# A change to a kernel

A Trainium2 kernel in Tile for eight cores. Each change is traced through the code before it is run; then its result is given, and at the end why.

## The inputs

From the reference program:

~~~python
kernel_name = 'mk_conv_attn_hybrid_d2_conv_nchw256_r4_436eb7'
~~~

The reference program's inputs, by name, type and shape, before any split over the cores:

~~~text
x: bfloat16 [16, 64, 16, 16]
L0_conv_W1: bfloat16 [64, 64]
L0_conv_b1: bfloat16 [64]
L0_conv_Wl: bfloat16 [9, 256, 128]
L0_conv_bl: bfloat16 [9, 128]
L0_conv_Wr: bfloat16 [9, 256, 128]
L0_conv_Wf: bfloat16 [128, 256]
L0_conv_bf: bfloat16 [256]
L0_conv_W2: bfloat16 [64, 64]
L0_conv_b2: bfloat16 [64]
L1_attn_W_in: bfloat16 [64, 256]
L1_attn_b_in: bfloat16 [256]
L1_attn_W_conv: bfloat16 [128, 128]
L1_attn_b_conv: bfloat16 [128]
L1_attn_A_log: bfloat16 [128, 16]
L1_attn_W_bc: bfloat16 [128, 32]
L1_attn_b_bc: bfloat16 [32]
L1_attn_W_dt: bfloat16 [128, 128]
L1_attn_b_dt: bfloat16 [128]
L1_attn_W_out: bfloat16 [128, 64]
L1_attn_b_out: bfloat16 [64]
L1_ffn_Wr: bfloat16 [64, 8]
L1_ffn_br: bfloat16 [8]
L1_ffn_ln_g: bfloat16 [8, 64]
L1_ffn_ln_b: bfloat16 [8, 64]
L1_ffn_W1: bfloat16 [8, 64, 256]
L1_ffn_b1: bfloat16 [8, 256]
L1_ffn_W2: bfloat16 [8, 256, 64]
L1_ffn_b2: bfloat16 [8, 64]
~~~

## The kernel

This version passes the check below.

~~~python
import contextlib
import ml_dtypes
import numpy as np
import concourse.bass as bass
import concourse.tile as tile
from concourse import mybir
F = mybir.ActivationFunctionType
A = mybir.AluOpType
BF = mybir.dt.bfloat16
F32 = mybir.dt.float32
EDGES = [("A", "B"), ("B", "A"), ("A", "C"), ("C", "A"), ("B", "C"), ("C", "B"), ("A", "A"), ("B", "B"), ("C", "C")]
NODES = {"A": (0, 32), "B": (32, 48), "C": (48, 64)}
TYPES = "ABC"
def input_shard_spec():
    return {"x": (("core_a", "core_b", "hbm"), None, None, None)}
def const_tables():
    eye = np.eye(128, dtype=np.float32)
    M = np.zeros((128, 134), np.float32)
    mask = np.zeros((128, 134), np.float32)
    ind9 = np.zeros((128, 128), np.float32)
    for b in range(2):
        M[np.arange(64), 64 * b + np.arange(64)] = 1
        mask[64 * b : 64 * b + 64, 64 * b : 64 * b + 64] = 1
        for ti, t in enumerate(TYPES):
            lo, hi = NODES[t]
            M[lo:hi, 128 + 2 * ti + b] = 1.0 / (hi - lo)
            mask[64 * b : 64 * b + 64, 128 + 2 * ti + b] = 1
            for i, e in enumerate(EDGES):
                if e[1] == t:
                    ind9[i, 64 * b + lo : 64 * b + hi] = 1
    pair = np.kron(np.eye(64), np.full((2, 2), 0.5)).astype(np.float32)
    bd = np.kron(np.eye(2), np.full((64, 64), 1.0 / 64)).astype(np.float32)
    bd0 = np.zeros((128, 128), np.float32)
    bd0[0:64] = 1.0 / 64
    cent = eye - bd
    Ez = np.zeros((128, 248), np.float32)
    Ez[np.arange(128), 120 + np.arange(128) // 16] = 1
    diag8 = np.tile(np.eye(8, dtype=np.float32).reshape(1, 64), (128, 1))
    S = np.zeros((128, 16, 8, 16), np.float32)
    for k in range(128):
        S[k, k // 8, k % 8, :] = 1
    b16 = lambda v: np.ascontiguousarray(v.reshape(128, -1).astype(ml_dtypes.bfloat16))
    raw = lambda v: np.ascontiguousarray(v).view(ml_dtypes.bfloat16)
    t1 = dict(pair=raw(pair), ident=b16(eye), M=b16(M), mask=b16(mask))
    t4 = dict(cent=b16(cent))
    t5 = dict(ind9=b16(ind9))
    t2 = dict(bd=b16(bd), bd0=b16(bd0), Ez=b16(Ez), diag8=b16(diag8))
    t3 = dict(S=b16(S))
    out = []
    for t in (t1, t2, t3, t4, t5):
        pos, cols = {}, 0
        for k, v in t.items():
            pos[k] = (cols, cols + v.shape[1])
            cols += v.shape[1]
        out.append((np.concatenate(list(t.values()), axis=1), pos))
    return out
def kernel(tc, ins, outs):
    nc = tc.nc
    out = outs[0]
    (c1v, c1p), (c2v, c2p), (c3v, c3p), (c4v, _), (c5v, _) = const_tables()
    with (
        tc.sbuf_pool(name="w", bufs=1) as wp,
        tc.sbuf_pool(name="s", bufs=2) as sp,
        tc.sbuf_pool(name="c", bufs=3) as cp,
        tc.sbuf_pool(name="a", bufs=12) as ap_,
        tc.psum_pool(name="big", bufs=3) as pbig,
        tc.psum_pool(name="mm", bufs=2) as pmm,
        tc.psum_pool(name="y", bufs=3) as py,
    ):
        def mm(dt=F32):
            return pmm.tile([128, 512], dt, name="mm")
        def big():
            return pbig.tile([128, 2, 256], F32, name="big")
        def W(shape, name, dt=BF):
            return wp.tile(shape, dt, name=name)
        ordered = contextlib.ExitStack()
        ordered.enter_context(tc.manual_schedule())
        q = nc.sync
        g = nc.gpsimd
        dup = lambda ap, n: ap.unsqueeze(0).broadcast_to([2, *n])
        half = lambda t: t[:]
        x = W([128, 256], "x")
        q.dma_start(out=x[:], in_=ins["x"][:].rearrange("b c h w -> (b c) (h w)"))
        c1 = W(list(c1v.shape), "c1")
        q.dma_start(out=c1[:], in_=nc.inline_tensor(c1v, "const_table_1")[:])
        w1d = W([128, 64], "w1d")
        q.dma_start(out=w1d[:], in_=dup(ins["L0_conv_W1"][:], [64, 64]))
        nc.scalar.preload_act_table_set("natural_log_exp_and_others")
        w1T = W([128, 129], "w1T")
        nc.vector.memset(w1T[64:128, :], 0.0)
        g.dma_start(out=w1T[0:64, 128:129], in_=ins["L0_conv_b1"][:].unsqueeze(1))
        wr = W([128, 9, 2, 128], "wr")
        for t in range(3):
            q.dma_start(out=wr[:, 3 * t : 3 * t + 3], in_=ins["L0_conv_Wr"][3 * t : 3 * t + 3].rearrange("i (p j) h -> p i j h", j=2))
        wl = W([128, 9, 2, 128], "wl")
        for t in range(3):
            q.dma_start(out=wl[:, 3 * t : 3 * t + 3], in_=ins["L0_conv_Wl"][3 * t : 3 * t + 3].rearrange("i (p j) h -> p i j h", j=2))
        w2bd = W([128, 128], "w2bd")
        nc.vector.memset(w2bd[:], 0.0)
        for b in range(2):
            r = slice(64 * b, 64 * b + 64)
            q.dma_start(out=w2bd[r, r], in_=ins["L0_conv_W2"][:])
        cent = W([128, 128], "cent")
        q.dma_start(out=cent[:], in_=nc.inline_tensor(c4v, "const_table_4")[:])
        cent = cent[:]
        wz = W([128, 512], "wz")
        nc.vector.memset(wz[:], 0.0)
        wf = W([128, 256], "wf")
        q.dma_start(out=wf[:], in_=ins["L0_conv_Wf"][:])
        bl = W([9, 128], "bl")
        g.dma_start(out=bl[:], in_=ins["L0_conv_bl"][:])
        ind9 = W([9, 128], "ind9")
        g.dma_start(out=ind9[:], in_=nc.inline_tensor(c5v[0:9], "const_table_5")[:])
        bfr = W([1, 256], "bfr")
        g.dma_start(out=bfr[:], in_=ins["L0_conv_bf"][:].unsqueeze(0))
        b2col = W([128, 1], "b2col")
        g.dma_start(out=b2col[:], in_=dup(ins["L0_conv_b2"][:].unsqueeze(1), [64, 1]))
        ones = W([1, 256], "ones")
        nc.vector.memset(ones[:], 1.0)
        epsb = W([128, 1], "epsb", F32)
        nc.vector.memset(epsb[:], 1e-5)
        vec = W([32, 128], "vec")
        nc.vector.memset(vec[:], 0.0)
        wfu = W([128, 2, 128], "wfu")
        nc.gpsimd.memset(wfu[:], 0.0)
        wing = W([128, 2, 128], "wing")
        nc.vector.memset(wing[:], 0.0)
        R = W([128, 2, 72], "R")
        nc.vector.memset(R[:], 0.0)
        win = W([128, 256], "win")
        q.dma_start(out=win[:], in_=dup(ins["L1_attn_W_in"][:], [64, 256]))
        wconv = W([128, 128], "wconv")
        q.dma_start(out=wconv[:], in_=ins["L1_attn_W_conv"][:])
        c2 = W(list(c2v.shape), "c2")
        q.dma_start(out=c2[:], in_=nc.inline_tensor(c2v, "const_table_2")[:])
        wdt = W([128, 128], "wdt")
        q.dma_start(out=wdt[:], in_=ins["L1_attn_W_dt"][:])
        wbc = W([128, 32], "wbc")
        q.dma_start(out=wbc[:], in_=ins["L1_attn_W_bc"][:])
        lgb = W([16, 64], "lgb")
        q.dma_start(out=lgb[0:8, :], in_=ins["L1_ffn_ln_g"][:])
        q.dma_start(out=lgb[8:16, :], in_=ins["L1_ffn_ln_b"][:])
        w1f = W([64, 8, 256], "w1f")
        q.dma_start(out=w1f[:], in_=ins["L1_ffn_W1"][:].rearrange("e d h -> d e h"))
        b1f = W([8, 256], "b1f")
        q.dma_start(out=b1f[:], in_=ins["L1_ffn_b1"][:])
        wrt = W([64, 8], "wrt")
        q.dma_start(out=wrt[:], in_=ins["L1_ffn_Wr"][:])
        brr = W([1, 8], "brr")
        q.dma_start(out=brr[:], in_=ins["L1_ffn_br"][:].unsqueeze(0))
        wout = W([128, 64], "wout")
        q.dma_start(out=wout[:], in_=ins["L1_attn_W_out"][:])
        woT = W([64, 129], "woT")
        q.dma_start(out=woT[:, 128:129], in_=ins["L1_attn_b_out"][:].unsqueeze(1))
        bo = W([1, 72], "bo")
        q.dma_start(out=bo[:, 0:64], in_=ins["L1_attn_b_out"][:].unsqueeze(0))
        c3 = W(list(c3v.shape), "c3")
        q.dma_start(out=c3[:], in_=nc.inline_tensor(c3v, "const_table_3")[:])
        w2f = W([128, 8, 2, 64], "w2f")
        q.dma_start(out=w2f[:], in_=ins["L1_ffn_W2"][:].rearrange("e (p j) d -> p e j d", j=2))
        b2f = W([8, 64], "b2f")
        q.dma_start(out=b2f[:], in_=ins["L1_ffn_b2"][:])
        g.dma_start(out=vec[0:16, :], in_=ins["L1_attn_A_log"][:].rearrange("(g c) n -> g (c n)", c=8))
        g.dma_start(out=vec[16:18, :], in_=ins["L1_attn_b_in"][:].rearrange("(a b) -> a b", a=2))
        g.dma_start(out=vec[18:19, :], in_=ins["L1_attn_b_conv"][:].unsqueeze(0))
        g.dma_start(out=vec[19:20, :], in_=ins["L1_attn_b_dt"][:].unsqueeze(0))
        g.dma_start(
            out=vec[20:22, :].rearrange("k (c n) -> k c n", n=16),
            in_=ins["L1_attn_b_bc"][:].rearrange("(k n) -> k n", k=2).unsqueeze(1).broadcast_to([2, 8, 16]),
        )
        part1 = lambda k: c1[:, c1p[k][0] : c1p[k][1]]
        part2 = lambda k: c2[:, c2p[k][0] : c2p[k][1]]
        pair = part1("pair").bitcast(F32)
        ident, M, mask = part1("ident"), part1("M"), part1("mask")
        bd, bd0, Ez, diag8 = (part2(k) for k in ("bd", "bd0", "Ez", "diag8"))
        S = c3[:].rearrange("p (g m) -> p g m", g=16)
        junk = py.tile([128, 512], F32, name="yp")
        def warm(n, cols=512):
            for _ in range(n):
                nc.tensor.matmul(junk[:, 0:cols], wz[:, 0:128], wz[:, 0:cols], start=True, stop=True)
        warm(5)
        warm(2, 256)
        warm(1, 128)
        st = W([128, 6], "st", F32)
        nc.vector.bn_stats(st[:], x[:])
        mv = W([128, 2], "mv", F32)
        nc.vector.bn_aggr(mv[:], st[:])
        nc.vector.scalar_tensor_tensor(mv[:, 1:2], mv[:, 0:1], mv[:, 0:1], mv[:, 1:2], A.mult, A.add)
        pw1 = mm(BF)
        pg = mm()
        nc.tensor.matmul(pg[:, 0:2], pair, mv[:], start=True, stop=True)
        nc.tensor.transpose(pw1[0:64, 0:128], w1d[:], ident)
        nc.scalar.copy(w1T[0:64, 0:128], pw1[0:64, 0:128])
        pxc = big()
        pxcv = pxc[:, 0, :]
        warm(2, 256)
        pw1b = big()
        nc.tensor.matmul(pw1b[:, 0, 0:134], w1T[:, 0:128], M, start=True, stop=True)
        pb1 = big()
        nc.tensor.matmul(pb1[0:1, 0, 0:134], w1T[:, 128:129], M, start=True, stop=True)
        po = py.tile([128, 512], F32, name="yp")
        warm(3, 256)
        gm = W([128, 2], "gm", F32)
        nc.vector.tensor_copy(gm[:], pg[:, 0:2])
        gv = W([128, 1], "gv", F32)
        nc.vector.scalar_tensor_tensor(gv[:], gm[:, 0:1], gm[:, 0:1], gm[:, 1:2], A.mult, A.subtract)
        gr = W([128, 1], "gr", F32)
        nc.scalar.activation(gr[:], gv[:], F.Ln, bias=epsb[:], scale=-1.0)
        nc.scalar.activation(gr[:], gr[:], F.Exp, scale=-0.5)
        w1bd = W([128, 134], "w1bd")
        nc.vector.tensor_mul(w1bd[:], pw1b[:, 0, 0:134], mask)
        b1row = W([1, 134], "b1row")
        nc.scalar.copy(b1row[:], pb1[0:1, 0, 0:134])
        xn = W([128, 256], "xn")
        nc.vector.tensor_scalar(xn[:], x[:], gm[:, 0:1], gr[:], A.subtract, A.mult)
        xv = xn[:].rearrange("p (f j) -> p j f", j=2)
        hf = W([128, 2, 134], "hf")
        phs = []
        for j in range(2):
            ph = mm()
            nc.tensor.matmul(ph[:, 0:134], xv[:, j, :], w1bd[:], start=True, stop=False)
            nc.tensor.matmul(ph[:, 0:134], ones[:, 0:128], b1row[:], start=False, stop=True)
            (nc.vector.tensor_copy if j == 0 else nc.scalar.copy)(hf[:, j, :], ph[:, 0:134])
        ov = po[:, 0:128].rearrange("p (b n) -> p b n", b=2)
        nc.tensor.matmul(po[:, 0:128], bl[:], ind9[:], start=True, stop=False)
        pf = big()
        nc.tensor.matmul(pf[:, 0, :], ones[:, 0:128], bfr[:], start=True, stop=False)
        for i, (src, dst) in enumerate(EDGES):
            lo, hi = NODES[dst]
            for j in range(2):
                nc.tensor.matmul(
                    ov[:, :, lo:hi], wr[:, i, j, :],
                    hf[:, j, 0:128].rearrange("p (b n) -> p b n", b=2)[:, :, lo:hi],
                    start=False, stop=False,
                )
        for i, (src, dst) in enumerate(EDGES):
            lo, hi = NODES[dst]
            m = 128 + 2 * TYPES.index(src)
            for j in range(2):
                nc.tensor.matmul(
                    ov[:, :, lo:hi], wl[:, i, j, :],
                    hf[:, j, m : m + 2].unsqueeze(2).broadcast_to([128, 2, hi - lo]),
                    start=False, stop=(i == 8 and j == 1),
                )
        pw2 = mm(BF)
        nc.tensor.transpose(pw2[:, 0:128], w2bd[:], ident)
        w2T = W([128, 128], "w2T")
        nc.vector.tensor_copy(w2T[:], pw2[:, 0:128])
        orl = W([128, 128], "orl")
        nc.scalar.activation(orl[:], po[:, 0:128], F.Relu, scale=1.0 / 3)
        pT2 = mm(BF)
        nc.tensor.transpose(pT2[:, 0:128], win[:, 0:128], ident)
        winT = W([128, 128], "winT")
        nc.vector.tensor_copy(winT[:], pT2[:, 0:128])
        nc.tensor.matmul(pf[:, 0, :], orl[:], wf[:], start=False, stop=True)
        pw2c = mm()
        nc.tensor.matmul(pw2c[:, 0:128], w2T[:], cent, start=True, stop=True)
        w2c = W([128, 128], "w2c")
        nc.scalar.copy(w2c[:], pw2c[:, 0:128])
        of = W([128, 256], "of")
        nc.vector.tensor_copy(of[:], pf[:, 0, :])
        b2bc = b2col[:, 0:1].broadcast_to([128, 256])
        nc.tensor.matmul(pxcv, cent, x[:], start=True, stop=False)
        nc.tensor.matmul(pxcv, cent, b2bc, start=False, stop=False)
        nc.tensor.matmul(pxcv, w2c[:], of[:], start=False, stop=True)
        pT = mm(BF)
        nc.tensor.transpose(pT[:, 0:32], vec[:], ident[0:32, 0:32])
        vt = W([128, 32], "vt", F32)
        binb = W([128, 1], "binb")
        nc.vector.tensor_copy(binb[:], pT[:, 16:17])
        nc.vector.tensor_copy(vt[:], pT[:, 0:32])
        pwf = mm()
        nc.tensor.matmul(pwf[:, 0:128], winT[:], wconv[:], start=True, stop=True)
        nc.tensor.matmul(pwf[:, 128:129], wconv[:], binb[:], start=True, stop=True)
        for b in range(2):
            r = slice(64 * b, 64 * b + 64)
            nc.vector.tensor_copy(wfu[r, b, :], pwf[r, 0:128])
            nc.gpsimd.tensor_copy(wing[r, b, :], win[r, 128:256])
        sq = W([128, 256], "sq")
        nc.scalar.activation(sq[:], pxcv, F.Square)
        aneg = W([128, 16], "aneg", F32)
        nc.scalar.activation(aneg[:], vt[:, 0:16], F.Exp)
        xcb = W([128, 256], "xcb")
        nc.vector.tensor_copy(xcb[:], pxcv)
        bfu = W([128, 2], "bfu", F32)
        nc.vector.tensor_add(bfu[:, 0:1], pwf[:, 128:129], vt[:, 18:19])
        nc.vector.tensor_scalar(bfu[:, 1:2], bfu[:, 0:1], -1.0, None, A.mult)
        warm(1)
        pvv = big()
        nc.tensor.matmul(pvv[:, 0, :], bd0, sq[:], start=True, stop=True)
        warm(2)
        pz0 = big()
        nc.tensor.matmul(pz0[:, 0, :], wfu[:, 0, :], xcb[:], start=True, stop=True)
        lr = W([128, 2, 256], "lr", F32)
        nc.scalar.activation(lr[:, 0, :], pvv[:, 0, :], F.Ln, bias=epsb[:])
        nc.scalar.activation(lr[:, 0, :], lr[:, 0, :], F.Exp, scale=-0.5)
        nc.tensor.matmul(pvv[:, 1, :], bd, sq[:], start=True, stop=True)
        tch = W([128, 256], "tch")
        pt = py.tile([128, 512], F32, name="yp")
        nc.tensor.matmul(pt[:, 0:256], ident, x[:], start=True, stop=False)
        nc.tensor.matmul(pt[:, 0:256], ident, b2bc, start=False, stop=False)
        nc.tensor.matmul(pt[:, 0:256], w2bd[:], of[:], start=False, stop=True)
        warm(2)
        xl = W([128, 256], "xl")
        wbr = W([128, 2, 8, 16], "wbr")
        nc.gpsimd.tensor_copy(wbr[:], wbc[:].rearrange("p (k n) -> p k n", k=2).unsqueeze(2).broadcast_to([128, 2, 8, 16]))
        w1a = W([128, 8, 256], "w1a")
        nc.gpsimd.memset(w1a[64:128], 0.0)
        xas = [W([128, 256], f"xa{b}") for b in range(2)]
        for b in range(2):
            nc.gpsimd.memset(xas[b][64:128, :], 0.0)
            nc.gpsimd.memset(xas[b][64:65, :], 1.0)
        nvt = W([128, 32], "nvt", F32)
        xc = W([128, 2, 256], "xc")
        dt = W([128, 2, 256], "dt")
        u = W([128, 2, 256], "u")
        gate = W([128, 2, 256], "gate")
        bcs = [[W([128, 256], f"bc{b}{k}") for k in range(2)] for b in range(2)]
        uss = [W([128, 16, 256], f"us{b}") for b in range(2)]
        wo = W([128, 72], "wo")
        brb = W([128, 8], "brb", F32)
        lgbT = W([64, 16], "lgbT", F32)
        b30 = W([128, 1], "b30", F32)
        def sigmoid(src, nbias, shape, name):
            e = sp.tile(shape, F32, name=name)
            nc.scalar.activation(e[:], src, F.Exp, bias=nbias, scale=-1.0)
            nc.scalar.activation(e[:], e[:], F.Ln, bias=1.0)
            nc.scalar.activation(e[:], e[:], F.Exp, scale=-1.0)
            return e
        def front_a(b):
            if b == 0:
                z = W([128, 256], "z0", F32)
                nc.vector.tensor_mul(z[:], pz0[:, 0, :], lr[:, 0, :])
            else:
                pz = big()
                nc.tensor.matmul(pz[:, 0, :], wfu[:, b, :], xl[:], start=True, stop=True)
                z = pz[:, 0, :]
            e = sigmoid(z[:] if b == 0 else z, bfu[:, 1:2], [128, 256], "sg")
            yield
            nc.vector.scalar_tensor_tensor(xc[:, b, :], z[:] if b == 0 else z, bfu[:, 0:1], e[:], A.add, A.mult)
        def front_b(b):
            pdt, pbc = big(), big()
            nc.tensor.matmul(pdt[:, 0, :], wdt[:], xc[:, b, :], start=True, stop=True)
            if b == 0:
                pdt2 = py.tile([128, 512], F32, name="yp")
                nc.tensor.matmul(pdt2[:, 0:256], wdt[:], xc[:, b, :], start=True, stop=True)
            for k in range(2):
                nc.tensor.matmul(pbc[:, k, :], wbr[:, k].rearrange("p c n -> p (c n)"), xc[:, b, :], start=True, stop=True)
            e2 = sp.tile([128, 256], F32, name="sp")
            nc.scalar.activation(e2[:], pdt[:, 0, :], F.Exp, bias=vt[:, 19:20])
            nc.scalar.activation(e2[:], e2[:], F.Ln, bias=1.0)
            m30 = sp.tile([128, 256], F32, name="m30")
            if b == 0:
                for k in range(2):
                    nc.scalar.activation(bcs[b][k][:], pbc[:, k, :], F.Identity, bias=vt[:, 20 + k : 21 + k])
                nc.scalar.copy(tch[:], pt[:, 0:256])
                nc.vector.tensor_scalar(m30[:], pdt2[:, 0:256], vt[:, 19:20], 30.0, A.add, A.max)
                nc.vector.memset(dt[:, b, 0:1], 1e30)
                nc.vector.tensor_tensor(dt[:, b, 1:256], e2[:, 1:256], m30[:, 1:256], A.min)
                nc.vector.scalar_tensor_tensor(u[:, b, 0:1], e2[:, 0:1], m30[:, 0:1], xc[:, b, 0:1], A.min, A.mult)
                nc.vector.tensor_mul(u[:, b, 1:256], dt[:, b, 1:256], xc[:, b, 1:256])
            else:
                nc.scalar.activation(m30[:], pdt[:, 0, :], F.Relu, bias=b30[:])
                for k in range(2):
                    nc.scalar.activation(bcs[b][k][:], pbc[:, k, :], F.Identity, bias=vt[:, 20 + k : 21 + k])
                yield
                nc.vector.scalar_tensor_tensor(dt[:, b, :], m30[:], 30.0, e2[:], A.add, A.min)
                yield
                nc.vector.tensor_mul(u[:, b, :], dt[:, b, :], xc[:, b, :])
            for gi in range(4 if b == 0 else 0, 16):
                nc.sync.dma_start(out=uss[b][:, gi, :], in_=u[8 * gi : 8 * gi + 8, b, :].unsqueeze(1).broadcast_to([8, 16, 256]))
            if b == 1:
                yield
                nc.vector.memset(dt[:, b, 0:1], 1e30)
        def gates_a():
            pgt = big()
            for b in range(2):
                nc.tensor.matmul(pgt[:, b, :], wing[:, b, :], xl[:], start=True, stop=True)
            e = sigmoid(pgt[:], nvt[:, 17:18], [128, 2, 256], "sgg")
            yield
            nc.vector.scalar_tensor_tensor(gate[:], pgt[:], vt[:, 17:18], e[:], A.add, A.mult)
        def prep_a():
            pl = mm(BF)
            nc.tensor.transpose(pl[0:64, 0:16], lgb[:], ident[0:16, 0:16])
            nc.vector.tensor_scalar(lgbT[:, 0:8], pl[0:64, 0:8], (1.0 + 1e-5) ** -0.5, None, A.mult)
            nc.vector.tensor_copy(lgbT[:, 8:16], pl[0:64, 8:16])
            nc.vector.tensor_scalar(nvt[:], vt[:], -1.0, None, A.mult)
            nc.vector.tensor_scalar(aneg[:], aneg[:], -1.0, None, A.mult)
            nc.vector.tensor_scalar(b30[:], vt[:, 19:20], -30.0, None, A.add)
        def prep_w1(es):
            for e in es:
                nc.vector.tensor_scalar(w1a[0:64, e, :], w1f[:, e, :], lgbT[:, e : e + 1], None, A.mult)
        def prep_b():
            zb = W([64, 8, 8], "zb")
            nc.gpsimd.tensor_mul(zb[:], diag8[0:64, :].rearrange("p (e k) -> p e k", e=8), lgbT[:, 8:16].unsqueeze(2).broadcast_to([64, 8, 8]))
            pr = mm()
            c64 = cent[0:64, 0:64]
            nc.tensor.matmul(pr[0:64, 0:8], c64, wrt[:], start=True, stop=True)
            nc.tensor.matmul(pr[64:128, 0:8], c64, wrt[:], start=True, stop=True)
            nc.tensor.matmul(pr[:, 8:16], ones[:, 0:128], brr[:], start=True, stop=True)
            pwT = mm(BF)
            nc.tensor.transpose(pwT[0:64, 0:128], wout[:], ident)
            nc.scalar.copy(R[0:64, 0, 64:72], pr[0:64, 0:8])
            nc.scalar.copy(R[64:128, 1, 64:72], pr[64:128, 0:8])
            nc.scalar.copy(brb[:], pr[:, 8:16])
            nc.scalar.copy(woT[:, 0:128], pwT[0:64, 0:128])
            yield
            pbb = mm()
            nc.tensor.matmul(pbb[0:8, 0:256], ident[0:8, 0:8], b1f[:], start=True, stop=False)
            for e in range(8):
                nc.tensor.matmul(pbb[0:8, 0:256], zb[:, e, :], w1f[:, e, :], start=False, stop=(e == 7))
            b1e = W([8, 256], "b1e")
            nc.scalar.copy(b1e[:], pbb[0:8, 0:256])
            nc.sync.dma_start(out=w1a[64:65, :, :], in_=b1e[:])
            yield
            pwo = mm()
            nc.tensor.matmul(pwo[:, 0:8], woT[:, 0:128], R[0:64, 0, 64:72], start=True, stop=True)
            nc.tensor.matmul(pwo[0:1, 8:16], woT[:, 128:129], R[0:64, 0, 64:72], start=True, stop=True)
            nc.scalar.copy(wo[:, 64:72], pwo[:, 0:8])
            nc.scalar.copy(bo[:, 64:72], pwo[0:1, 8:16])
            yield
        mines = [W([128, 256], f"mine{b}") for b in range(2)]
        nc.gpsimd.tensor_copy(R[0:64, 0, 0:64], ident[0:64, 0:64])
        nc.gpsimd.tensor_copy(R[64:128, 1, 0:64], ident[64:128, 64:128])
        nc.gpsimd.tensor_copy(wo[:, 0:64], wout[:])
        yps, a_, bb_ = {}, {}, {}
        fl = lambda t: t[:].rearrange("p k t -> p (k t)")
        four = lambda t: fl(t).rearrange("p (g t) -> p g t", g=4)
        POOL_BB = (3, 6, 8, 11, 14)
        a1 = W([128, 2, 16, 128], "a1", F32)
        h1 = W([128, 16, 128], "h1")
        a0 = W([128, 16], "a0", F32)
        cy = W([128, 16], "cy", F32)
        tss = [slice(128 * i, 128 * i + 128) for i in range(2)]
        def split(s):
            return (s - 8) // 4, 4 * (s % 4)
        def decay(s):
            b, c = divmod(s, 8)
            pa = big()
            for k in (0, 1, 0, 1) if s > 1 else (0, 1):
                nc.tensor.matmul(pa[:, k, :], S[:, 2 * c + k, :], dt[:, b, :], start=True, stop=True)
            if b == 0:
                a_[s] = ap_.tile([128, 2, 256], F32, name="a")
            for k in range(2):
                gi = 2 * c + k
                sc = aneg[:, gi : gi + 1]
                if b == 0:
                    nc.scalar.activation(a_[s][:, k, :], pa[:, k, :], F.Exp, scale=sc)
                else:
                    nc.scalar.activation(a1[:, :, gi, :], pa[:, k, :].rearrange("p (h t) -> p h t", h=2), F.Exp, scale=sc)
        def drive(s):
            b, c = divmod(s, 8)
            bb = cp.tile([128, 2, 256], BF, name="bb", bufs=6)
            eng = nc.gpsimd if s in POOL_BB else nc.vector
            if s < 2:
                brep = bcs[b][0][:].unsqueeze(1).broadcast_to([128, 2, 256])
                pu = mm()[:].rearrange("p (k t) -> p k t", k=2)
                for k in range(2):
                    nc.tensor.matmul(pu[:, k, :], S[:, 2 * c + k, :], u[:, b, :], start=True, stop=True)
                for k in (0, 1) if s == 0 else (slice(0, 2),):
                    nc.vector.tensor_mul(bb[:, k], pu[:, k], brep[:, k])
            elif b == 0:
                brep = bcs[b][0][:].unsqueeze(1).broadcast_to([128, 2, 256])
                eng.tensor_mul(bb[:], uss[b][:, 2 * c : 2 * c + 2, :], brep)
            else:
                h, g0 = split(s)
                brep = bcs[b][0][:, tss[h]].unsqueeze(1).broadcast_to([128, 4, 128])
                eng.tensor_mul(four(bb), uss[b][:, g0 : g0 + 4, tss[h]], brep)
            bb_[s] = bb
        hs = {}
        def scan(s):
            bb = fl(bb_.pop(s))
            op = nc.vector.tensor_tensor_scan
            if s < 8:
                h = cp.tile([128, 2, 256], BF, name="h")
                a = fl(a_.pop(s))
                for r in (slice(0, 256), slice(256, 512)) if s == 0 else (slice(0, 512),):
                    op(fl(h)[:, r], a[:, r], bb[:, r], 0.0, A.mult, A.add)
                hs[s] = h[:]
                return
            half, g0 = split(s)
            h = h1[:, g0 : g0 + 4, :] if half == 0 else four(cp.tile([128, 2, 256], BF, name="h"))
            op(h.rearrange("p g t -> p (g t)"), a1[:, half, g0 : g0 + 4, :].rearrange("p g t -> p (g t)"), bb, 0.0, A.mult, A.add)
            hs[s] = h
        def carry_a():
            nc.gpsimd.tensor_copy(a0[:], a1[:, 1, :, 0])
            nc.gpsimd.memset(a1[:, 1, :, 0], 0.0)
        def carry_b(lo, hi):
            nc.vector.tensor_mul(cy[:, lo:hi], a0[:, lo:hi], h1[:, lo:hi, 127])
        def carry_c(s):
            h, g0 = split(s)
            c0 = four(bb_[s])[:, :, 0]
            nc.vector.tensor_add(c0, c0, cy[:, g0 : g0 + 4])
        hcs = {}
        def read(s):
            b, c = divmod(s, 8)
            hc = cp.tile([128, 2, 256], BF, name="hc", bufs=6)
            eng = nc.vector if s == 15 else nc.gpsimd
            if b == 0:
                eng.tensor_mul(hc[:], hs.pop(s), bcs[b][1][:].unsqueeze(1).broadcast_to([128, 2, 256]))
            else:
                h, g0 = split(s)
                eng.tensor_mul(four(hc), hs.pop(s), bcs[b][1][:, tss[h]].unsqueeze(1).broadcast_to([128, 4, 128]))
            hcs[s] = hc
        def gather(s):
            hc = hcs.pop(s)
            if s < 8:
                key, g0, n, w = 0, 2 * s, 2, 256
                src = hc[:]
            else:
                h, g0 = split(s)
                key, n, w, src = 1 + h, 4, 128, four(hc)
            if g0 == 0:
                yps[key] = py.tile([128, 512], F32, name="yp")
            for k in range(n):
                gi = g0 + k
                nc.tensor.matmul(yps[key][:, 0:w], Ez[:, 120 - 8 * gi : 248 - 8 * gi], src[:, k, :], start=(gi == 0), stop=(gi == 15))
        eps = 1e-5
        eps2 = W([128, 1], "eps2", F32)
        nc.gpsimd.memset(eps2[:], eps * eps / (1.0 + eps))
        mh = W([128, 2], "mh", F32)
        nc.gpsimd.memset(mh[:], -0.5)
        epk = W([128, 2], "epk", F32)
        nc.gpsimd.memset(epk[:, 0:1], eps * eps / (1.0 + eps))
        nc.gpsimd.memset(epk[:, 1:2], eps)
        def warm2(n):
            for _ in range(n):
                t = big()
                nc.tensor.matmul(t[:].rearrange("p k t -> p (k t)"), wz[:, 0:128], wz[:], start=True, stop=True)
        b8 = lambda t: t.unsqueeze(2).broadcast_to([128, 2, 8])
        class Ffn:
            def __init__(self, b):
                self.b, self.r = b, slice(64 * b, 64 * b + 64)
                self.phs, self.hes, self.pyes, self.pes = {}, {}, {}, {}
            def head(self):
                self.p2 = mm()[:, 0:144].rearrange("p (i d) -> p i d", i=2)
                for i in range(2):
                    nc.tensor.matmul(self.p2[:, i, :], tch[:, tss[i]], R[:, self.b, :], start=(i == 0), stop=False)
                    nc.tensor.matmul(self.p2[:, i, :], ones[:, 0:128], bo[:], start=False, stop=False)
            def tokens(self):
                yg = sp.tile([128, 256], BF, name="yg")
                nc.vector.tensor_mul(yg[:], yps[self.b][:, 0:256], gate[:, self.b, :])
                for i in range(2):
                    nc.tensor.matmul(self.p2[:, i, :], yg[:, tss[i]], wo[:], start=False, stop=(i == 1))
            def stats(self):
                s6 = sp.tile([128, 2, 6], F32, name="s6")
                self.mv2 = sp.tile([128, 2, 2], F32, name="mv2")
                for i in range(2):
                    nc.vector.bn_stats(s6[:, i, :], self.p2[:, i, 0:64])
                for i in range(2):
                    nc.vector.bn_aggr(self.mv2[:, i, :], s6[:, i, :])
                self.rs = sp.tile([128, 2, 2], F32, name="rs")
                var = self.mv2[:, :, 1]
                if self.b == 0:
                    nc.scalar.activation(self.rs[:, 0, :], var, F.Ln, bias=eps2[:])
                    nc.scalar.activation(self.rs[:, 1, :], var, F.Ln, bias=epsb[:])
                    nc.scalar.activation(self.rs[:], self.rs[:], F.Exp, scale=-0.5)
                    nc.scalar.preload_act_table_set("gelu_and_others")
                else:
                    vv = sp.tile([128, 2, 2], F32, name="vv")
                    nc.vector.tensor_tensor(vv[:], var.unsqueeze(1).broadcast_to([128, 2, 2]), epk[:].unsqueeze(2).broadcast_to([128, 2, 2]), A.add)
                    for k in range(2):
                        nc.gpsimd.tensor_tensor(self.rs[:, k, :], vv[:, k, :], mh[:], A.pow)
            def norm(self):
                xt = sp.tile([128, 2, 64], BF, name="xt")
                px = pbig.tile([128, 1024], BF, name="big")
                mv2, rs, p2 = self.mv2, self.rs, self.p2
                xa = xas[self.b]
                if self.b == 0:
                    nmr = sp.tile([128, 2], F32, name="nmr")
                    nc.vector.scalar_tensor_tensor(nmr[:], mv2[:, :, 0], -1.0, rs[:, 0, :], A.mult, A.mult)
                for i in range(2):
                    if self.b == 0:
                        nc.scalar.activation(xt[:, i, :], p2[:, i, 0:64], F.Identity, bias=nmr[:, i : i + 1], scale=rs[:, 0, i : i + 1])
                    else:
                        nc.vector.tensor_scalar(xt[:, i, :], p2[:, i, 0:64], mv2[:, i, 0:1], rs[:, 0, i : i + 1], A.subtract, A.mult)
                    nc.tensor.transpose(px[0:64, tss[i]], xt[:, i, :], ident)
                self.tb = sp.tile([128, 2, 64], BF, name="tb")
                nc.scalar.copy(self.tb[:], p2[:, :, 0:64])
                if self.b == 0:
                    nc.scalar.copy(xa[0:64, :], px[0:64, 0:256])
                else:
                    nc.vector.tensor_copy(xa[0:64, :], px[0:64, 0:256])
            def route(self):
                self.lg = sp.tile([128, 2, 8], F32, name="lg")
                self.m8 = sp.tile([128, 2, 8], F32, name="m8")
                for i in range(2):
                    nc.vector.scalar_tensor_tensor(self.lg[:, i, :], self.p2[:, i, 64:72], self.rs[:, 1, i : i + 1], brb[:], A.mult, A.add)
                for i in range(2):
                    nc.vector.max(self.m8[:, i, :], self.lg[:, i, :])
                self.df = sp.tile([128, 2], F32, name="df")
                nc.vector.tensor_sub(self.df[:], self.m8[:, :, 0], self.m8[:, :, 1])
                self.wt = sp.tile([128, 2, 8], F32, name="wt")
                self.wa = sp.tile([128, 2, 8], F32, name="wa")
                nc.vector.tensor_tensor(self.wa[:], self.lg[:], b8(self.m8[:, :, 1]), A.is_ge)
                nc.vector.tensor_tensor(self.wt[:], self.lg[:], b8(self.m8[:, :, 0]), A.is_ge)
            def tanh(self):
                self.th = sp.tile([128, 2], F32, name="th")
                nc.scalar.activation(self.th[:], self.df[:], F.Tanh, scale=0.5)
            def w2(self):
                self.w2s = sp.tile([128, 2], F32, name="w2s")
                nc.scalar.activation(self.w2s[:], self.th[:], F.Copy, bias=0.5, scale=-0.5)
            def weights(self):
                wt, wa = self.wt, self.wa
                self.wtb = wtb = sp.tile([128, 2, 8], BF, name="wtb")
                self.wT = sp.tile([8, 256], BF, name="wT")
                nc.vector.tensor_mul(wa[:], wa[:], b8(self.w2s[:]))
                nc.vector.tensor_mul(wt[:], wt[:], b8(self.th[:]))
                nc.vector.tensor_add(wtb[:], wt[:], wa[:])
                nc.vector.tensor_add(wt[:], wt[:], wa[:])
            def weights_t(self):
                pwt = pbig.tile([128, 1024], BF, name="big") if self.b == 0 else pmm.tile([128, 1024], BF, name="mm")
                for i in range(2):
                    nc.tensor.transpose(pwt[0:8, tss[i]], self.wtb[:, i, :], ident)
                (nc.scalar.copy if self.b == 0 else nc.vector.tensor_copy)(self.wT[:], pwt[0:8, 0:256])
            def hidden(self, e):
                self.phs[e] = big()
                for j in (0, 1, 0, 1) if self.b == 0 and e < 4 else (0, 1):
                    nc.tensor.matmul(self.phs[e][:, j, :], w1a[:, e, :].rearrange("p (f j) -> p j f", j=2)[:, j, :], xas[self.b][:], start=True, stop=True)
            def residual(self):
                self.pfin = mm()
                for i in range(2):
                    nc.tensor.matmul(self.pfin[self.r, tss[i]], self.tb[:, i, :], ident, start=(i == 0), stop=False)
            def gelu(self, e):
                self.hes[e] = cp.tile([128, 2, 256], BF, name="he", bufs=6)
                nc.scalar.activation(self.hes[e][:], self.phs.pop(e)[:], F.Gelu)
            def down(self, es, k):
                y = self.pyes[k] = py.tile([128, 2, 2, 64], F32, name="yp")
                for n, e in enumerate(es):
                    he = self.hes.pop(e)
                    for i in range(2):
                        for j in range(2):
                            nc.tensor.matmul(y[:, i, n, :], he[:, j, tss[i]], w2f[:, e, j, :], start=(n == 0 and i == 0 and j == 0), stop=(e == es[-1] and i == 1 and j == 1))
                    yield
            def weigh(self, es, k):
                n, e = len(es), es[0]
                self.pes[k] = cp.tile([128, 2, 2, 64], BF, name="pe", bufs=5)
                nc.vector.tensor_mul(self.pes[k][:, :, 0:n, :], self.pyes.pop(k)[:, :, 0:n, :], self.wt[:, :, e : e + n].unsqueeze(3).broadcast_to([128, 2, n, 64]))
            def total(self, es, k, last=False):
                pe = self.pes.pop(k)
                for i in range(2):
                    for m in range(len(es)):
                        nc.tensor.matmul(self.pfin[self.r, tss[i]], pe[:, i, m, :], ident, start=False, stop=(last and i == 1 and m == len(es) - 1))
            def bias(self):
                nc.tensor.matmul(self.pfin[self.r, 0:256], b2f[:], self.wT[:], start=False, stop=False)
            def done(self):
                (nc.vector.tensor_copy if self.b == 0 else nc.scalar.copy)(mines[self.b][self.r, :], self.pfin[self.r, 0:256])
        class Half:
            def __init__(self, h):
                self.h, self.t = h, tss[h]
                self.phs, self.hes, self.pyes, self.pes = {}, {}, {}, {}
            def tokens(self):
                if self.h == 0:
                    sh["p2"] = mm()
                p2 = self.p2 = sh["p2"][:, 72 * self.h : 72 * self.h + 72]
                nc.tensor.matmul(p2, tch[:, self.t], R[:, 1, :], start=True, stop=False)
                nc.tensor.matmul(p2, ones[:, 0:128], bo[:], start=False, stop=False)
                yg = sp.tile([128, 128], BF, name="ygh")
                nc.vector.tensor_mul(yg[:], yps[1 + self.h][:, 0:128], gate[:, 1, self.t])
                nc.tensor.matmul(p2, yg[:], wo[:], start=False, stop=True)
            def stats(self):
                s6 = sp.tile([128, 6], F32, name="s6h")
                self.mv2 = sp.tile([128, 2], F32, name="mv2h")
                nc.vector.bn_stats(s6[:], self.p2[:, 0:64])
                nc.vector.bn_aggr(self.mv2[:], s6[:])
                self.rs = sp.tile([128, 2], F32, name="rsh")
                vv = sp.tile([128, 2], F32, name="vvh")
                nc.vector.tensor_tensor(vv[:], self.mv2[:, 1:2].broadcast_to([128, 2]), epk[:], A.add)
                nc.gpsimd.tensor_tensor(self.rs[:], vv[:], mh[:], A.pow)
            def norm(self):
                xt = sp.tile([128, 64], BF, name="xth")
                px = pbig.tile([128, 1024], BF, name="big")
                nc.vector.tensor_scalar(xt[:], self.p2[:, 0:64], self.mv2[:, 0:1], self.rs[:, 0:1], A.subtract, A.mult)
                nc.tensor.transpose(px[0:64, 0:128], xt[:], ident)
                (nc.scalar.copy if self.h == 0 else nc.vector.tensor_copy)(xas[1][0:64, self.t], px[0:64, 0:128])
            def keep(self):
                self.tb = sp.tile([128, 64], BF, name="tbh")
                nc.scalar.copy(self.tb[:], self.p2[:, 0:64])
            def route(self):
                lg = sp.tile([128, 8], F32, name="lgh")
                m8 = sp.tile([128, 8], F32, name="m8h")
                nc.vector.scalar_tensor_tensor(lg[:], self.p2[:, 64:72], self.rs[:, 1:2], brb[:], A.mult, A.add)
                nc.vector.max(m8[:], lg[:])
                self.df = sp.tile([128, 1], F32, name="dfh")
                nc.vector.tensor_sub(self.df[:], m8[:, 0:1], m8[:, 1:2])
                self.wt = sp.tile([128, 8], F32, name="wth")
                self.wa = sp.tile([128, 8], F32, name="wah")
                nc.vector.tensor_scalar(self.wa[:], lg[:], m8[:, 1:2], None, A.is_ge)
                nc.vector.tensor_scalar(self.wt[:], lg[:], m8[:, 0:1], None, A.is_ge)
            def tanh(self):
                self.th = sp.tile([128, 1], F32, name="thh")
                nc.scalar.activation(self.th[:], self.df[:], F.Tanh, scale=0.5)
            def weights(self):
                w2s = sp.tile([128, 1], F32, name="w2h")
                nc.vector.tensor_scalar(w2s[:], self.th[:], -0.5, 0.5, A.mult, A.add)
                nc.vector.tensor_scalar(self.wa[:], self.wa[:], w2s[:], None, A.mult)
                nc.vector.scalar_tensor_tensor(self.wt[:], self.wt[:], self.th[:], self.wa[:], A.mult, A.add)
                self.wtb = sp.tile([128, 8], BF, name="wtbh")
                nc.vector.tensor_copy(self.wtb[:], self.wt[:])
            def hidden(self, p):
                t = self.phs[p] = big()
                for n in range(2):
                    for j in range(2):
                        nc.tensor.matmul(t[:, n, tss[j]], w1a[:, 2 * p + n, :].rearrange("p (f j) -> p j f", j=2)[:, j, :], xas[1][:, self.t], start=True, stop=True)
            def gelu(self, p):
                self.hes[p] = cp.tile([128, 2, 256], BF, name="he", bufs=6)
                nc.scalar.activation(self.hes[p][:], self.phs.pop(p)[:], F.Gelu)
            def down(self, ps, p):
                if p == ps[0]:
                    self.pyes[ps] = py.tile([128, 8, 64], F32, name="yp")
                y, he = self.pyes[ps], self.hes.pop(p)
                for n in range(2):
                    for j in range(2):
                        nc.tensor.matmul(y[:, 2 * (p - ps[0]) + n, :], he[:, n, tss[j]], w2f[:, 2 * p + n, j, :], start=(p == ps[0] and n == 0 and j == 0), stop=(p == ps[-1] and n == 1 and j == 1))
            def weigh(self, ps):
                n, e = 2 * len(ps), 2 * ps[0]
                self.pes[ps] = cp.tile([128, 4, 64], BF, name="peh", bufs=5)
                nc.vector.tensor_mul(self.pes[ps][:, 0:n, :], self.pyes.pop(ps)[:, 0:n, :], self.wt[:, e : e + n].unsqueeze(2).broadcast_to([128, n, 64]))
            def residual(self):
                if self.h == 0:
                    sh["pfin"] = mm()
                nc.tensor.matmul(sh["pfin"][64:128, self.t], self.tb[:], ident, start=(self.h == 0), stop=False)
            def total(self, ps, last=False):
                pe = self.pes.pop(ps)
                n = 2 * len(ps)
                for m in range(n):
                    nc.tensor.matmul(sh["pfin"][64:128, self.t], pe[:, m, :], ident, start=False, stop=(last and m == n - 1))
        sh = {}
        def bias1(halves):
            pwt = pmm.tile([128, 1024], BF, name="mm")
            for f in halves:
                nc.tensor.transpose(pwt[0:8, f.t], f.wtb[:], ident)
            wT = sp.tile([8, 256], BF, name="wT")
            nc.vector.tensor_copy(wT[:], pwt[0:8, 0:256])
            nc.tensor.matmul(sh["pfin"][64:128, 0:256], b2f[:], wT[:], start=False, stop=False)
        def finish(gn):
            for _ in gn:
                pass
        fa = [front_a(0), front_a(1)]
        fb = [front_b(0), front_b(1)]
        ga, pb = gates_a(), prep_b()
        next(fa[0])
        prep_a()
        nc.scalar.activation(lr[:, 1, :], pvv[:, 1, :], F.Ln, bias=epsb[:])
        nc.scalar.activation(lr[:, 1, :], lr[:, 1, :], F.Exp, scale=-0.5)
        nc.gpsimd.tensor_mul(xl[:], xcb[:], lr[:, 1, :])
        next(pb)
        warm(4)
        prep_w1(range(0, 3))
        finish(fa[0])
        prep_w1(range(3, 8))
        finish(fb[0])
        warm(2)
        decay(0)
        drive(0)
        decay(1)
        next(fa[1])
        warm(2)
        scan(0)
        drive(1)
        decay(2)
        f0, fh = Ffn(0), [Half(0), Half(1)]
        p, q_ = fh
        def fill(s):
            if s == 0:
                next(pb)
                decay(3)
                next(pb)
            elif s == 1:
                finish(fa[1])
                decay(4)
            elif s == 2:
                next(fb[1])
                decay(5)
            elif s == 3:
                decay(6)
                next(fb[1])
            elif s == 4:
                finish(fb[1])
                decay(7)
                next(ga)
            elif s == 5:
                decay(8)
            elif s == 6:
                decay(9)
                decay(10)
                finish(ga)
            elif s in (7, 8):
                decay(2 * s - 3)
                decay(2 * s - 2)
            elif s == 9:
                decay(15)
                f0.head()
                f0.tokens()
            elif s == 11:
                f0.route()
                warm2(6)
                f0.norm()
                f0.hidden(0)
                f0.hidden(1)
                f0.residual()
                f0.gelu(0)
                f0.tanh()
                f0.w2()
                f0.hidden(2)
            elif s == 12:
                f0.gelu(1)
                f0.hidden(3)
                d0 = f0.down((0, 1), 0)
                next(d0)
                next(d0)
                f0.gelu(2)
                f0.hidden(4)
                f0.gelu(3)
                f0.hidden(5)
            elif s == 13:
                d0 = f0.down((2, 3), 1)
                next(d0)
                next(d0)
                f0.gelu(4)
                f0.hidden(6)
                f0.gelu(5)
                f0.hidden(7)
                f0.gelu(6)
                f0.gelu(7)
        ahead = {8: (12,), 9: (9, 13), 10: (10,), 12: (15,)}
        for s in range(16):
            if 0 < s < 8 and 2 < s + 1 < 8 and s + 1 not in POOL_BB:
                drive(s + 1)
            for k in ahead.get(s, ()):
                drive(k)
            if s == 0:
                drive(2)
            elif s == 4:
                next(fb[1])
            elif s == 10:
                carry_a()
            elif 12 <= s:
                carry_c(s)
                if s == 12:
                    carry_b(12, 16)
            if s == 15:
                p.stats()
            if s:
                scan(s)
            if s == 10:
                carry_b(0, 12)
                f0.stats()
            if s + 2 in POOL_BB and s != 9:
                drive(s + 2)
            read(s)
            if s == 14:
                p.tokens()
            if s >= 9:
                gather(s - 2)
            fill(s)
            if 2 <= s < 9:
                gather(s - 2)
            if s == 9:
                warm2(2)
            if s == 9:
                drive(11)
        gather(14)
        gather(15)
        f0.weights()
        pairs = [(0, 1), (2, 3), (4, 5), (6, 7)]
        p.norm()
        p.keep()
        q_.tokens()
        p.hidden(0)
        p.hidden(1)
        p.gelu(0)
        f0.weigh(pairs[0], 0)
        f0.weights_t()
        p.gelu(1)
        finish(f0.down(pairs[2], 2))
        q_.stats()
        f0.total(pairs[0], 0)
        p.hidden(2)
        p.gelu(2)
        p.route()
        p.tanh()
        q_.norm()
        p.hidden(3)
        p.gelu(3)
        q_.hidden(0)
        q_.keep()
        f0.weigh(pairs[1], 1)
        finish(f0.down(pairs[3], 3))
        f0.total(pairs[1], 1)
        f0.bias()
        q_.hidden(1)
        q_.gelu(0)
        f0.weigh(pairs[2], 2)
        q_.route()
        q_.tanh()
        f0.weigh(pairs[3], 3)
        f0.total(pairs[2], 2)
        q_.hidden(2)
        q_.gelu(1)
        p.weights()
        q_.weights()
        f0.total(pairs[3], 3, True)
        f0.done()
        L, H, H2, H3 = (0, 1), (2, 3), (2,), (3,)
        p.residual()
        p.down(L, 0)
        p.down(L, 1)
        q_.residual()
        q_.hidden(3)
        q_.gelu(2)
        p.weigh(L)
        p.down(H, 2)
        p.down(H, 3)
        bias1(fh)
        q_.gelu(3)
        p.weigh(H)
        p.total(L)
        q_.down(L, 0)
        q_.down(L, 1)
        p.total(H)
        q_.weigh(L)
        q_.down(H2, 2)
        q_.total(L)
        q_.weigh(H2)
        q_.down(H3, 3)
        q_.total(H2)
        q_.weigh(H3)
        q_.total(H3, True)
        nc.scalar.copy(mines[1][64:128, :], sh["pfin"][64:128, 0:256])
        ordered.close()
        every = [W([128, 8, 256], f"every{b}") for b in range(2)]
        ov = out[:].rearrange("(r b) c h w -> b c r (h w)", r=8)
        for b in range(2):
            r = slice(64 * b, 64 * b + 64)
            with tc.collective(replica_groups=[list(range(8))], shared_outs=[every[b][r]], sems=1) as cc:
                (recv,) = cc.sems
                inc = cc.remote_dma_broadcast_einops(every[b][r], mines[b][r, :], remote_sem=recv, repeat="R p f -> S p R f")
                cc.wait_inc(recv, inc, acquire=[every[b][r]])
            nc.sync.dma_start(out=ov[b], in_=every[b][r])
~~~

## The check

Each version is built for the chip and then run in the instruction-level simulator with its race detector on. The run must end, and the outputs must be finite and agree with the reference within bounds. A version can fail by a data race, a semaphore race, a deadlock, NaN or inf, wrong values, a read of memory that it has not written, or a refusal by the build. The simulator fills memory that was never written with NaN and refuses most reads of bytes that still belong to an earlier tile. Tile gives a tile its slot at its first write; tiles of one tag take their slots in the order in which the code first writes them, while other ready work may be reordered; a deadlock over slots is found when the kernel is built.

## Change 1, to the kernel above

~~~diff
--- before.py
+++ after.py
@@ -426,7 +426,7 @@
         yps, a_, bb_ = {}, {}, {}
         fl = lambda t: t[:].rearrange("p k t -> p (k t)")
         four = lambda t: fl(t).rearrange("p (g t) -> p g t", g=4)
-        POOL_BB = (3, 6, 8, 11, 14)
+        POOL_BB = (3, 6, 8, 12, 14)
         a1 = W([128, 2, 16, 128], "a1", F32)
         h1 = W([128, 16, 128], "h1")
         a0 = W([128, 16], "a0", F32)
@@ -763,20 +763,20 @@
         p, q_ = fh
         def fill(s):
             if s == 0:
-                next(pb)
+                finish(fa[1])
                 decay(3)
                 next(pb)
             elif s == 1:
-                finish(fa[1])
+                next(fb[1])
                 decay(4)
+                next(pb)
             elif s == 2:
                 next(fb[1])
                 decay(5)
             elif s == 3:
+                finish(fb[1])
                 decay(6)
-                next(fb[1])
             elif s == 4:
-                finish(fb[1])
                 decay(7)
                 next(ga)
             elif s == 5:
@@ -790,11 +790,19 @@
                 decay(2 * s - 2)
             elif s == 9:
                 decay(15)
+                carry_a()
                 f0.head()
+                drive(10)
                 f0.tokens()
+            elif s == 10:
+                drive(11)
+                carry_b(0, 12)
+                f0.stats()
+                warm2(5)
             elif s == 11:
+                carry_b(12, 16)
                 f0.route()
-                warm2(6)
+                warm2(4)
                 f0.norm()
                 f0.hidden(0)
                 f0.hidden(1)
@@ -804,6 +812,7 @@
                 f0.w2()
                 f0.hidden(2)
             elif s == 12:
+                drive(15)
                 f0.gelu(1)
                 f0.hidden(3)
                 d0 = f0.down((0, 1), 0)
@@ -823,30 +832,23 @@
                 f0.hidden(7)
                 f0.gelu(6)
                 f0.gelu(7)
-        ahead = {8: (12,), 9: (9, 13), 10: (10,), 12: (15,)}
         for s in range(16):
             if 0 < s < 8 and 2 < s + 1 < 8 and s + 1 not in POOL_BB:
                 drive(s + 1)
-            for k in ahead.get(s, ()):
-                drive(k)
             if s == 0:
                 drive(2)
-            elif s == 4:
+            elif s == 3:
                 next(fb[1])
-            elif s == 10:
-                carry_a()
+            elif s == 9:
+                drive(9)
+                drive(13)
             elif 12 <= s:
                 carry_c(s)
-                if s == 12:
-                    carry_b(12, 16)
             if s == 15:
                 p.stats()
             if s:
                 scan(s)
-            if s == 10:
-                carry_b(0, 12)
-                f0.stats()
-            if s + 2 in POOL_BB and s != 9:
+            if s + 2 in POOL_BB:
                 drive(s + 2)
             read(s)
             if s == 14:
@@ -858,8 +860,6 @@
                 gather(s - 2)
             if s == 9:
                 warm2(2)
-            if s == 9:
-                drive(11)
         gather(14)
         gather(15)
         f0.weights()
~~~

### Trace

1. The hunks in order.
 - `POOL_BB` swaps 11 for 12, so `drive(12)` writes its tag `bb` tile on GpSimd and `drive(11)` on VectorE.
 - `fill(0)` to `fill(4)`: `finish(fa[1])`, the `fb[1]` steps and the second and third `next(pb)` move. They touch `xc`, `dt`, `u`, `bcs[1]`, `uss[1]`, `w1a`, `wo`, `bo` and tags `big` and `mm`.
 - `fill(9)`: `carry_a()` and `drive(10)` are placed around `f0.head()`.
 - A new `fill(10)` holds `drive(11)`, `carry_b(0, 12)`, `f0.stats()` and `warm2(5)`.
 - `fill(11)` gains `carry_b(12, 16)` and its warm-up count falls to 4. `fill(12)` gains `drive(15)`.
 - The loop loses `ahead` and the old carry, stats and drive lines. It gains `next(fb[1])` at s=3 and `drive(9)`, `drive(13)` at s=9.

2. Is each step driven exactly once, before its scan?
 - 0 and 1 run before the loop, and s=0 drives 2.
 - The line `if s + 2 in POOL_BB:` drives 3 at s=1, 6 at s=4, 8 at s=6, 12 at s=10 and 14 at s=12. At s=9, s+2 is 11, no longer in the tuple, so dropping `and s != 9` adds nothing.
 - The line `if 0 < s < 8 and 2 < s + 1 < 8 ...` drives 4 at s=3, 5 at s=4 and 7 at s=6.
 - s=9 drives 9 and 13 before `scan(9)`. `fill(9)` drives 10, `fill(10)` drives 11, `fill(12)` drives 15.
 All sixteen appear once, and each precedes `scan(s)`; `carry_c(12)` to `carry_c(15)` also find their `bb_` entries.

3. Can the six slots of `bb` jam? First writes go 0 to 9, then 13, 10, 12, 11, 14, 15. `scan` is the last reader. After `drive(13)` at s=9 the live tiles are 9 and 13. After `drive(11)` in `fill(10)`, 10 has been scanned and 13, 12 and 11 live. After `drive(15)` in `fill(12)`, 13, 14 and 15 live. The count never nears six, so no tile waits on a scan written later.

4. Generator `fb[1]` has three yields: after the `bcs` writes, after `dt`, and after `u` with its DMAs.
 - `fill(1)` runs the first part, `fill(2)` writes `dt`, the s=3 branch writes `u` and starts the `uss[1]` loads, and `fill(3)` runs `nc.vector.memset(dt[:, b, 0:1], 1e30)`.
 - Does the multiplication for `u` read the 1e30? No: the memset is in the fourth part.
 - The first part reads `xc[:, 1]`, written by `finish(fa[1])` in `fill(0)`, and `b30`, written by `prep_a()`.
 - The first `dt[:, 1]` reader is `decay(8)` in `fill(5)`, and the first `uss[1]` reader is `drive(8)` at s=6. Both come later.

5. Generator `pb` was advanced once before the loop. `fill(0)` now runs the `pbb` part, with the DMA into `w1a[64:65]`; `fill(1)` runs the `pwo` part. `wo[:, 64:72]` and `bo[:, 64:72]` are first read by `f0.head()` and `f0.tokens()` in `fill(9)`. `w1a` is first read in `f0.hidden(0)` of `fill(11)`. Every writer precedes its reader.

6. PSUM tag `big` has three slots. The `pz` of `fa[1]` is held until `finish(fa[1])`, now ahead of `decay(3)`, so it is held for less time. `pdt` and `pbc` of `fb[1]` get all their readers before the first yield, so `decay(4)` in the same fill can take a slot. `pgt` is held from `fill(4)` to `fill(6)` while `decay(8)`, 9 and 10 rotate through the other two. The `warm2` tiles have one TensorE writer and no reader, so the later count change holds nothing.

7. Tag `mm` has two slots. `pu` of drives 0 and 1 is released by VectorE before `pbb` and `pwo` matter, and both of those are read by ScalarE copies in their own part. `self.p2` of `f0` takes one slot at `fill(9)` and `pfin` the other at `fill(11)`. The next request is `p.tokens()` at s=14, after `f0.route()` and the `tb` copy finish with `p2`. Tag `yp`: at s=14, `p.tokens()` ends `yps[1]` before `gather(12)` asks for a tile, with the two `down` outputs live. That closes.

8. Does `carry_a()` run too early? It copies `a1[:, 1, :, 0]` and zeroes it, so all of `decay(8)` to `decay(15)` must come first. These fall at s=5 (8), 6 (9, 10), 7 (11, 12), 8 (13, 14) and 9 (15), and in `fill(9)` the line `decay(15)` stands directly before `carry_a()`. No decay rewrites the zeroed column afterwards. Scans 8 to 11 use half 0, and the half-1 scans start at s=12.

9. Carry products: `carry_b(0, 12)` reads `h1[:, 0:12, 127]`. `split` gives scans 8, 9, 10 the groups 0-3, 4-7 and 8-11, and `fill(10)` follows `scan(10)`. `carry_b(12, 16)` reads groups 12-15, written by `scan(11)`, and sits in `fill(11)` after it. `carry_c(12)` then needs `cy[0:4]` and `carry_c(15)` needs `cy[12:16]`; both exist. `carry_c(12)` adds in place on VectorE to a tile written by GpSimd, and Tile places that wait.

10. Operands of the engine swap: `drive(12)` multiplies `uss[1][:, 0:4, 128:256]` by `bcs[1][0]`, all SBUF, and its output is SBUF. The Trainium skill's GPSIMD page bars only PSUM from that engine. `drive(11)` on VectorE has the same kind of operands, starting at partition 0.

11. `f0.stats()` now runs in `fill(10)`, after `gather(8)`. Its input `p2` was closed by `f0.tokens()` in `fill(9)`, where `gather(7)` had already finished `yps[0]`, and `gate` was finished in `fill(6)`. It ends with `preload_act_table_set("gelu_and_others")`. Does any later Exp or Ln run under the wrong set? The last ones are `decay(15)` at s=9 and the pair inside `stats` itself; the second half uses `A.pow` on GpSimd. The Trainium skill's ScalarE page warns that a missing function gives wrong numbers without a fault, and none is left here.

12. Forecast: no fault was found. The riskiest new access is the earlier `carry_a()` overwriting `a1[:, 1, :, 0]`, closed by `decay(15)` standing before it in `fill(9)`. The changed drive order is closed by the slot count of step 3. The version should build, run to the end and agree with the reference.

Verdict before the run: it passes the check (chance of passing: 93 in 100).

### Result

The version passed the check.

## Why change 1 passed

A near version read memory that it had not written, or went out of bounds:

~~~text
concourse.bass_interp.WorkerFailure: Worker process crashed during simulation: 1 (exit code 1), 2 (exit code 1), 3 (exit code 1), 4 (exit code 1), 5 (exit code 1), 6 (exit code 1), 7 (exit code 1), 8 (exit code 1)
Worker 1 raised RuntimeError: Attempt to read data for sbuf tensor a1_385 (id: 86) accessed memory that's partially uninitialized
(The other workers' errors are in this exception's `raised`, and on stderr.)
~~~

From that version to this one:

~~~diff
--- before.py
+++ after.py
@@ -791,4 +791,5 @@
             elif s == 9:
                 decay(15)
+                carry_a()
                 f0.head()
                 drive(10)
@@ -848,6 +849,4 @@
             if s:
                 scan(s)
-            if s == 9:
-                carry_a()
             if s + 2 in POOL_BB:
                 drive(s + 2)
~~~

The order was most easily lost at `carry_a()`. It reads all sixteen groups of `a1[:, 1, :, 0]` and then zeroes that column. Each `decay(s)` of the second half fills two groups: `decay(13)` and `decay(14)` come at s=8, and `decay(15)`, which fills groups 14 and 15, comes only in `fill(9)`. In this version `decay(15)` stands directly before `carry_a()`, so the whole column is written first. `carry_b(0, 12)` follows `scan(10)`, `carry_b(12, 16)` follows `scan(11)`, and `carry_c(12)` comes after both.

The near version ran `carry_a()` under `if s == 9:` right after `scan(s)`, ahead of `fill(s)`. Groups 14 and 15 of `a1` then had no writer yet. Its message, that `a1_385` "accessed memory that's partially uninitialized", fits this. The message names no instruction, but the two versions differ only in where `carry_a()` stands, and its one read of `a1` is `nc.gpsimd.tensor_copy(a0[:], a1[:, 1, :, 0])`. Even without that refusal, `decay(15)` would afterwards have overwritten the zeros in column 0 of those groups (not run).

The rule comes from the code and the message: a dependency reaches only to writers placed earlier in the code, and a read such as this `tensor_copy`'s of bytes never written is refused.

On a chip. No chip run of this version is shown, and a pass in the simulator leaves that open.

The trace in hindsight. The forecast was right, and step 8 decided it: it listed `decay(8)` to `decay(15)` by their s values and placed `carry_a()` after the last of them. The near version fails at exactly that ordering. One sentence of step 4 is wrong as written: the first reader of `dt[:, 1]` is the multiplication for `u` in the third part of `fb[1]`, which the same step discusses, and `decay(8)` is only the first reader after the memset; the conclusion stands. The pass shows that the slots of steps 3, 6 and 7 do not deadlock in the checker, and it agrees with the order of the `fb[1]` parts in step 4 and of the carry products in step 9. No step rested on left-out lines.

To carry over. When a call that reads or clears a whole buffer is moved inside a software-pipelined loop, list the iteration and the place within it where each slice's producer runs, down to the last slice, and check that the call comes after that one.
